# A change to a kernel

A Trainium2 kernel in raw Bass for eight cores. Each change is traced through the code before it is run; then its result is given, and at the end why.

## The inputs

From the reference program:

~~~python
kernel_name = 'mk_prb_d1_jaxref_r4_2d4126'
~~~

The reference program's inputs, by name, type and shape, before any split over the cores:

~~~text
L0_attn_x: float32 [8, 512, 256]
L0_attn_W_q: float32 [256, 256]
L0_attn_b_q: float32 [256]
L0_attn_W_k: float32 [256, 256]
L0_attn_b_k: float32 [256]
L0_attn_W_v: float32 [256, 256]
L0_attn_b_v: float32 [256]
L0_attn_W_o: float32 [256, 256]
L0_attn_b_o: float32 [256]
L0_attn_rel_k_table: float32 [5, 16]
L0_attn_rel_v_table: float32 [5, 16]
L0_ffn_W_r: float32 [256, 256]
L0_ffn_W_k: float32 [256, 256]
L0_ffn_W_v: float32 [256, 256]
L0_ffn_mu_r: float32 [256]
L0_ffn_mu_k: float32 [256]
~~~

## The kernel

This version passes the check below. Parts that the changes do not touch are left out, as marked.

~~~python
from contextlib import ExitStack
import numpy as np
import concourse.bass as bass
from concourse import mybir
F32 = mybir.dt.float32
F16 = mybir.dt.float16
ALU = mybir.AluOpType
AX = mybir.AxisListType
ACT = mybir.ActivationFunctionType
CORES = 8
P = 128
SEQ, E = 512, 256
HEADS, HD = 16, 16
CH = E // P
TB = SEQ // P
GROUP = 4
NG = HEADS // GROUP
PAIRS = HEADS // 2
SCALE = 0.25
M_UNIT = 64.0
TWO_UNITS = float(np.full(2, M_UNIT, np.float16).view(np.float32)[0])
MASKED = -1e30
EPS = 1e-5
M_ROW = 3 * HD
APART = 64
KEY_AT = [768, 0, 512, 384]
HEAD_COLS = 1280
STACK_ROWS = 64
SETS = [(pair, 1) for pair in range(PAIRS)]
SET_OF = list(range(PAIRS))
EARLY_SETS = 2
SHIFT = 112
(B_Q, B_K, B_V, REL_0, REL_1, REL_2, MU_R, MU_K, REL_V0) = range(0, 18, 2)
COLS = 18
WARM_UP = 12
STEPS = 64
LAST = 128
FILLS = [[(0, 0)], [(3, 384), (1, 0)], [(2, 0)]]
PV_ORDER = [0, 1, 3, 2]
POOL_ORDER = [
    ("low", 0, 0), ("prod", 0, 0), ("prod", 0, 1), ("low", 0, 1), ("low", 1, 0), ("low", 1, 1), ("prod", 1, 0),
    ("prod", 1, 1), ("sides", 0), ("residual", 0), ("residual", 1), ("mask", 0, 0), ("mask", 0, 1), ("mask", 0, 3),
    ("sides", 1), ("mask", 0, 2), ("near", 0, 0), ("near", 0, 1), ("mask", 1, 0), ("mask", 1, 1), ("mask", 1, 3),
    ("near", 0, 2), ("near", 1, 0), ("mask", 1, 2), ("mask", 2, 0), ("mask", 2, 1), ("mask", 2, 3), ("mask", 2, 2),
    ("near", 0, 3), ("mask", 3, 0), ("mask", 3, 1), ("near", 1, 1), ("near", 1, 2), ("near", 1, 3), ("mask", 3, 3),
    ("mask", 3, 2), ("near", 2, 0), ("mask", 4, 0), ("near", 2, 1), ("mask", 4, 1), ("near", 2, 2), ("mask", 4, 3),
# ... lines 47 to 50 left out
SP_ORDER = [
# ... lines 52 to 57 left out
PE_AT = {
# ... lines 59 to 73 left out
    71: [("pv", 3, 0), ("pv", 3, 1)], 72: [("pv", 3, 3), ("pv", 3, 2)], 73: [("o", 0), ("heads", 3)],
    74: [("o", 1), ("yT", 1, 0)], 75: [("yT", 1, 1), ("o", 2)], 76: [("o", 3)],
}
ACT_AT = {
    1: [("take_k_near", 1)], 3: [("take_k", 1)], 4: [("mask_pair", 2)], 5: [("take_q", 1)],
    9: [("relu", 0), ("mask_pair", 3)], 11: [("v", 0)], 13: [("band", 0)], 16: [("relu", 1)], 17: [("m_row", 0)],
    19: [("m_row", 1)], 21: [("v", 1)], 23: [("exp", 0, 0)], 24: [("exp", 0, 1)], 26: [("exp", 0, 2), ("exp", 0, 3)],
    28: [("exp", 0, 4)], 29: [("band", 1)], 30: [("tanh", 0)], 31: [("exp", 1, 0)], 32: [("m_row", 2), ("exp", 1, 1)],
# ... lines 82 to 85 left out
    55: [("exp", 4, 3)], 56: [("exp", 4, 4), ("exp", 5, 0)], 57: [("band_exp", 2), ("exp", 5, 1)], 58: [("m_row", 6)],
    59: [("oT", 1)], 60: [("exp", 5, 2)], 61: [("exp", 5, 3)], 62: [("exp", 5, 4)], 64: [("exp", 6, 0)],
    65: [("m_row", 7), ("exp", 6, 1)], 66: [("band_exp", 3)], 67: [("exp", 6, 2)], 68: [("exp", 6, 3)],
    69: [("exp", 6, 4), ("yT", 0)], 70: [("exp", 7, 0)], 71: [("exp", 7, 1)], 72: [("oT", 2)], 73: [("exp", 7, 2)],
    74: [("exp", 7, 3)], 75: [("exp", 7, 4)], 79: [("oT", 3)], 84: [("yT", 1)],
}
DVE_AT = {
    11: [("square", 0)], 13: [("beside", 0, 0)], 14: [("beside", 0, 1)], 16: [("settle", 0), ("settle", 1)],
    19: [("square", 1)], 30: [("shift", 0), ("settle", 2)], 32: [("settle", 3)], 34: [("shift", 1)], 38: [("beside", 1, 0)],
    42: [("beside", 1, 1)], 44: [("settle", 4), ("ffn", 0)], 49: [("settle", 5), ("denom", 0)], 50: [("invert", 0)],
    55: [("shift", 2), ("settle", 6)], 56: [("ffn", 1)], 64: [("denom", 1), ("settle", 7)],
    65: [("shift", 3), ("normalise", 0)], 66: [("invert", 1), ("normalise", 1)], 67: [("denom", 2), ("invert", 2)],
    68: [("normalise", 2), ("denom", 3)], 69: [("invert", 3), ("normalise", 3)], 70: [("yT_end",), ("out", 0)],
    71: [("out", 1)],
}
def mixer_block(nc, x, w_qk_in, w_rest_in, cols_in_dram, rows_in_dram, out):
    with ExitStack() as ctx:
        def sb(name, shape, dt=F32):
            return ctx.enter_context(nc.sbuf_tensor(name, shape, dt))
        def sem(name):
            return ctx.enter_context(nc.semaphore(name))
# ... lines 107 to 123 left out
        k_own_bias, k_prev_bias = sb("k_own_bias", [P, CH]), sb("k_prev_bias", [P, CH])
        rest_r, rest_k = sb("rest_r", [P, CH]), sb("rest_k", [P, CH])
        v_bias = sb("v_bias", [P, CH])
# ... lines 127 to 135 left out
        split_q = [nc.dram_tensor(f"split_q{c}", (2 * P, SEQ), F16, kind="Internal").ap() for c in range(CH)]
        split_k = [nc.dram_tensor(f"split_k{c}", (2 * P, SEQ), F16, kind="Internal").ap() for c in range(CH)]
        band = [sb(f"band{c}", [P, 2 * 8 * TB + 1])[:, 1:].rearrange("p (a h t) -> p a h t", a=2, h=8) for c in range(CH)]
        beside = [sb(f"beside{c}", [P, 8, TB]) for c in range(CH)]
# ... lines 140 to 148 left out
        v0 = sb("v0", [P, TB, HEADS, 2 * HD])
        v_own, v_next, v_prev = (sb(n, [P, TB, E]) for n in ("v_own", "v_next", "v_prev"))
        oT = [sb(f"oT{g}", [P, SEQ]) for g in range(NG)]
        denom, inv = ([sb(f"{n}{g}", [P, TB, GROUP]) for g in range(NG)] for n in ("denom", "inv"))
        num = [sb(f"num{g}", [P, TB * GROUP * HD + 1])[:, 1:].rearrange("p (t h d) -> p t h d", h=GROUP, d=HD) for g in range(NG)]
        y = xn
        yT = sb("yT", [P, CH, SEQ])
        dx, xr, xk = (sb(n, [P, CH, SEQ]) for n in ("dx", "xr", "xk"))
# ... lines 157 to 159 left out
        result = w_sum
        probs = [sb(f"probs{i}", [P, GROUP, HEAD_COLS]) for i in (1, 0)][::-1]
        qf, kf = sb("qf", [P, CH, SEQ]), sb("kf", [P, CH, SEQ])
        k_own, k_prev = sb("k_own", [P, CH, SEQ]), sb("k_prev", [P, CH, SEQ])
        band_prod = sb("band_prod", [P, CH, 2, SEQ])
        def psum(name, *shape):
            return ctx.enter_context(nc.psum_tensor(name, [P, *shape], F32))
        bank = [psum(f"bank{i}", SEQ) for i in range(3)]
        fill_banks = psum("fill_banks", 3, SEQ)
        bank += [fill_banks[:, i, :] for i in range(3)] + [psum(f"bank{i}", SEQ) for i in (6, 7)]
        max_bank, fill_bank, o_bank, turn = bank[0:3], bank[3:6], bank[6], bank[7]
        xn_bank = {(0, 0): bank[6], (1, 0): bank[7], (0, 1): bank[3], (1, 1): bank[1]}
        proj_bank = {(0, 0): bank[4], (1, 0): bank[5], (0, 1): bank[6], (1, 1): bank[7]}
        ffn_k_bank, gate_bank, ffn_v_bank, attn_bank, y_bank = (
            (o_bank, o_bank), (o_bank, o_bank), (turn, turn), (bank[1], bank[2]), (bank[3], turn))
# ... lines 175 to 178 left out
        warm_ready, ident_ready, consts_ready, cols_ready, rows_ready = (
            sem(n) for n in ("warm_ready", "ident_ready", "consts_ready", "cols_ready", "rows_ready"))
# ... lines 181 to 183 left out
        proj_made = [sem("k_made"), sem("q_made")]
        kh_made, kf_made, qf_made, qh_made, q_masked, q_masked_act = (
            sem(n) for n in ("kh_made", "kf_made", "qf_made", "qh_made", "q_masked", "q_masked_act"))
        k_near_made = sem("k_near_made")
        low_made, split_stored, stack_loaded = [sem("k_low_made"), sem("q_low_made")], [], []
        for c in range(CH):
            split_stored.append([sem(f"stored_{n}{c}") for n in ("kh", "qh", "kl", "ql")])
            stack_loaded.append(sem(f"stack_loaded{c}"))
        prod_made, pairs_summed, band_taken, beside_made = (
            sem(n) for n in ("prod_made", "pairs_summed", "band_taken", "beside_made"))
        max_scored = [sem("first_max_scored"), sem("second_max_scored")]
        max_taken, m_rounded, m_turned, m_copied, band_shifted, band_exped = (
            sem(n) for n in ("max_taken", "m_rounded", "m_turned", "m_copied", "band_shifted",
                             "band_exped"))
        m_row = [sem(f"m_row{s}") for s in range(len(SETS))]
        v_made, v_taken, v_sides_made, v_shifted = (
            sem(n) for n in ("v_made", "v_taken", "v_sides_made", "v_shifted"))
        scored = [sem("first_scored"), sem("second_scored")]
        probs_made, probs_masked, o_added, o_taken = (
            sem(n) for n in ("probs_made", "probs_masked", "o_added", "o_taken"))
# ... lines 204 to 206 left out
        y_turned, yT_stored, yT_end_stored, attn_made, summed = (
            sem(n) for n in ("y_turned", "yT_stored", "yT_end_stored", "attn_made", "summed"))
        dx_made, xk_made, xr_made, ffn_k_made, relu_made, squared, gate_made, tanh_made = (
            sem(n) for n in ("dx_made", "xk_made", "xr_made", "ffn_k_made", "relu_made", "squared", "gate_made",
                             "tanh_made"))
# ... lines 212 to 214 left out
        def heads_of(s):
            first, n = SETS[s]
            return 2 * first, 2 * (first + n)
        def in_chunk(s):
            lo, hi = heads_of(s)
            return lo // 8, slice(lo % 8, lo % 8 + hi - lo)
        block = ctx.enter_context(nc.Block())
        @block.sync
        def _(sp):
# ... lines 224 to 235 left out
            def store(c, n):
                src, dst, ready, value = ((kh, split_k, kh_made, c + 1), (qh, split_q, qh_made, c + 1),
                                          (kl, split_k, low_made[0], c + 1), (ql, split_q, low_made[1], c + 1))[n]
                half = n // 2
                sp.wait_ge(ready, value)
                sp.dma_start(dst[c].rearrange("(r l i) t -> l r i t", l=2, i=4)[half], src[:, c, :]).then_inc(split_stored[c][n], 16)
            def load(c, part, b):
                stored, stack, src, slab = (((0,), k_stack, split_k, 0), ((1, 3), q_stack, split_q, 0),
                                            ((1,), q_stack, split_q, 2), ((2,), k_stack, split_k, 2))[part]
                sp.wait_ge(stack_ends, 2)
                for n in stored:
                    sp.wait_ge(split_stored[c][n], 16)
                halves = src[c].rearrange("(b e l i) t -> l b e (i t)", b=2, l=2, i=4)
                rows = (halves[0, b].unsqueeze(1).to_broadcast([HD, 2, 4 * SEQ]),
                        src[c].rearrange("(b r i) t -> b r (i t)", b=2, i=4)[b], halves[0, b], halves[1, b])[part]
                at, height = APART * b + HD * slab, (2 * HD, 2 * HD, HD, HD)[part]
                sp.dma_start(stack[at:at + height, 4 * c:4 * c + 4, :].rearrange("p i t -> p (i t)"),
                             rows).then_inc(stack_loaded[c], 16)
            def store_m(s):
                sp.wait_ge(m_copied, s + 1)
                sp.dma_start(q_stack[M_ROW::APART, s, :].rearrange("b (t q) -> b t q", q=P),
                             mT[s][:, :]).then_inc(m_row[s], 16)
            def shift(n):
                if n == 0:
                    sp.wait_ge(v_sides_made, 2)
                    sp.wait_ge(consts_ready, 5)
                dst, src = ((v_prev[1:SHIFT + 1, :, :], v_next[0:SHIFT, :, :]), (v_prev[SHIFT + 1:P, :, :], v_next[SHIFT:P - 1, :, :]),
                            (v_prev[0:1, 1:TB, :], v_next[P - 1:P, 0:TB - 1, :]))[n]
                sp.dma_start(dst, src).then_inc(v_shifted, 16)
            jobs = dict(store=store, load=load, m=store_m, shift=shift)
            for job, *args in SP_ORDER:
                jobs[job](*args)
            out_rows = out.rearrange("(t p) e -> p t e", p=P)
            for j in range(2):
                sp.wait_ge(summed, j + 1)
                sp.dma_start(out_rows[:, 2 * j:2 * j + 2, :], result[:, 2 * j:2 * j + 2, :]).then_inc(out_stored, 16)
            sp.wait_ge(out_stored, 32)
        @block.gpsimd
        def _(pool):
# ... lines 275 to 299 left out
            nc.gpsimd.memset(v_prev[0:1, 0, :], 0.0).then_inc(consts_ready, 1)
            pool.wait_ge(consts_ready, 5)
            pool.wait_ge(rows_in, 16)
            for dst, r in ((rel_v_own, 2), (rel_v_prev, 1)):
                nc.gpsimd.tensor_tensor(dst[:, :], rel_v_all[:, r, :], rel_v_all[:, 0, :],
                                        ALU.subtract).then_inc(rows_ready, 1)
            pool.wait_ge(cols_ready, 6)
            pool.wait_ge(rows_ready, 2)
            def low_half(c, n):
                whole, high, low, made, high_made = ((kf, kh, kl, kf_made, kh_made), (qf, qh, ql, qf_made, qh_made))[n]
                pool.wait_ge(made, c + 1)
                pool.wait_ge(high_made, c + 1)
                nc.gpsimd.tensor_tensor(low[:, c, :], whole[:, c, :], high[:, c, :], ALU.subtract).then_inc(low_made[n], 1)
            def band_product(c, a):
                pool.wait_ge(k_near_made, 2 * c + 1 + a)
                pool.wait_ge(qf_made, c + 1)
                if a == 0:
                    made = nc.gpsimd.tensor_tensor(band_prod[:, c, 0, :], k_own[:, c, :], qf[:, c, :], ALU.mult)
                else:
                    made = nc.gpsimd.tensor_tensor(band_prod[:, c, 1, 1:SEQ], k_prev[:, c, 0:SEQ - 1], qf[:, c, 1:SEQ], ALU.mult)
                made.then_inc(prod_made, 1)
            def value_sides(n):
                dst, rel = ((v_next, rel_v_prev), (v_own, rel_v_own))[n]
                wide = [P, TB * HEADS, HD]
                pool.wait_ge(v_taken, 2)
                nc.gpsimd.tensor_tensor(dst[:, :, :].rearrange("p t (h d) -> p (t h) d", d=HD),
                                        v0[:, :, :, 0:HD].rearrange("p t h d -> p (t h) d"),
                                        rel[:, :].unsqueeze(1).to_broadcast(wide), ALU.add).then_inc(v_sides_made, 2)
            def mask(pair, j):
                pool.wait_ge(probs_made, 5 * pair + (2, 4, 5, 4)[j])
                width = P if j == TB - 1 else P + 1
                part = probs[pair // 2 % 2][:, 2 * (pair % 2):2 * (pair % 2) + 2, KEY_AT[j]:KEY_AT[j] + width]
                nc.gpsimd.affine_select(out=part, in_=part, compare_op=ALU.is_ge, fill=0.0, base=-2,
                                        pattern=[[0, 2], [1, width]], channel_multiplier=-1).then_inc(probs_masked, 1)
            def near_values(g, step):
# ... lines 335 to 340 left out
                if step == 0:
                    pool.wait_ge(band_exped, g + 1)
                    nc.gpsimd.tensor_tensor(band_sum[g][:, :, :], own_e, prev_e, ALU.add).then_inc(band_step, 1)
                elif step == 1:
                    pool.wait_ge(v_sides_made, 4)
                    if g > 0:
                        pool.wait_ge(band_values, g)
                    nc.gpsimd.tensor_tensor(band_a[:, :, :, :], own, own_e.rearrange("p h t -> p t h").unsqueeze(3).to_broadcast(wide),
                                            ALU.mult).then_inc(band_step, 1)
                elif step == 2:
                    pool.wait_ge(v_shifted, 48)
                    nc.gpsimd.tensor_tensor(band_b[:, :, :, :], prev, prev_e.rearrange("p h t -> p t h").unsqueeze(3).to_broadcast(wide),
                                            ALU.mult).then_inc(band_step, 1)
                else:
                    pool.wait_ge(band_step, 3 * g + 3)
                    nc.gpsimd.tensor_tensor(band_v[g][:, :, :, :], band_a[:, :, :, :], band_b[:, :, :, :],
                                            ALU.add).then_inc(band_values, 1)
            def residual(j):
                w = slice(2 * j, 2 * j + 2)
                nc.gpsimd.tensor_tensor(w_sum[:, w, :], x_nat[:, w, :], b_o_all.unsqueeze(1).to_broadcast([P, 2, E]),
                                        ALU.add).then_inc(residual_made, 1)
            def add_ffn(j):
                w = slice(2 * j, 2 * j + 2)
                pool.wait_ge(ffn_taken, j + 1)
                pool.wait_ge(residual_made, j + 1)
                nc.gpsimd.tensor_tensor(w_sum[:, w, :], w_sum[:, w, :], gate[:, w, :], ALU.add).then_inc(ffn_added, 1)
            jobs = dict(low=low_half, prod=band_product, sides=value_sides, mask=mask, near=near_values, residual=residual,
                        add_ffn=add_ffn)
            for job, *args in POOL_ORDER:
                jobs[job](*args)
        @block.scalar
        def _(act):
            nc.scalar.dma_start(cols[:, :], cols_in_dram).then_inc(cols_in, 16)
            act.wait_ge(warm_ready, 3)
            nc.scalar.activation(table_of_sqrt[:, :], eps_col[:, :], ACT.Sqrt)
            for j in range(2):
                act.wait_ge(aggr_made, j + 1)
                nc.scalar.activation(root[:, 2 * j:2 * j + 2], mean_var[:, 2 * j:2 * j + 2, 1], ACT.Sqrt,
                                     bias=eps_col[:, 0:1]).then_inc(roots_made, 1)
            nc.scalar.activation(table_of_exp[:, :], eps_col[:, :], ACT.Exp)
            for j in range(2):
                act.wait_ge(xn_turned, j + 1)
                at = 1 + 2 * P * j
                nc.scalar.activation(xf[:, 0, at:at + 2 * P], xn_bank[0, j][:, 0:2 * P], ACT.Copy).then_inc(xf_act, 1)
            def take_k(c):
                act.wait_ge(proj_made[0], c + 1)
                act.wait_ge(cols_ready, 6)
                for dst, made in ((kh, kh_made), (kf, kf_made)):
                    nc.scalar.activation(dst[:, c, :], proj_bank[0, c][:, :], ACT.Identity,
                                         bias=k_bias[:, c:c + 1]).then_inc(made, 1)
            def take_k_near(c):
                act.wait_ge(proj_made[0], c + 1)
                act.wait_ge(cols_ready, 6)
                for dst, bias in ((k_own, k_own_bias), (k_prev, k_prev_bias)):
                    nc.scalar.activation(dst[:, c, :], proj_bank[0, c][:, :], ACT.Identity,
                                         bias=bias[:, c:c + 1]).then_inc(k_near_made, 1)
            def take_q(c):
                act.wait_ge(proj_made[1], c + 1)
                act.wait_ge(cols_in, 16)
                for dst, made in ((qh, qh_made), (qf, qf_made)):
                    nc.scalar.activation(dst[:, c, :], proj_bank[1, c][:, :], ACT.Identity,
                                         bias=cols[:, B_Q + c:B_Q + c + 1]).then_inc(made, 1)
            def take_band(c):
                act.wait_ge(pairs_summed, c + 1)
                nc.scalar.activation(band[c][:, :, :, :].rearrange("p a h t -> p (a h) t"),
                                     turn[:, 0:2 * 8 * TB].rearrange("p (t a h) -> p (a h) t", a=2, h=8), ACT.Copy).then_inc(band_taken, 1)
            def mask_pair(i):
                nc.scalar.activation(q_pair[:, i, :], qh[:, 0, :], ACT.Copy, scale=pair_ones[:, i:i + 1]).then_inc(q_masked_act, 1)
            def take_v(j):
                act.wait_ge(v_made, j + 1)
                nc.scalar.activation(v0[:, 2 * j:2 * j + 2, :, 0:HD], fill_bank[j][:, :].rearrange("p (t h d) -> p t h d", t=2, d=HD),
                                     ACT.Copy).then_inc(v_taken, 1)
            def take_m(s):
                lo, hi = heads_of(s)
                act.wait_ge(m_turned, s + 1)
                nc.scalar.activation(mT[s][:, :], turn[0:(hi - lo) * TB, 0:P // 2].bitcast(F16), ACT.Copy).then_inc(m_copied, 1)
                if s < EARLY_SETS:
                    act.wait_ge(m_copied, s + 1)
                    nc.scalar.dma_start(q_stack[M_ROW::APART, s, :].rearrange("b (t q) -> b t q", q=P),
                                        mT[s][:, :]).then_inc(m_row[s], 16)
            def exp_band(g):
                hs = slice(GROUP * g, GROUP * (g + 1))
                act.wait_ge(band_shifted, g + 1)
                nc.scalar.activation(band_exp[:, :, hs, :], band_arg[:, :, hs, :], ACT.Exp, scale=SCALE).then_inc(band_exped, 1)
            def take_oT(g):
                act.wait_ge(o_added, g + 1)
                nc.scalar.activation(oT[g][:, :], o_bank[:, :], ACT.Copy).then_inc(o_taken, 1)
            def take_yT(c):
                act.wait_ge(y_turned, 2 + c)
                tokens = slice(0, SEQ // (1 + c))
                nc.scalar.activation(yT[:, c, tokens], y_bank[1 - c][:, tokens], ACT.Identity, bias=v_bias[:, c:c + 1]).then_inc(yT_stored, 1)
            def relu(c):
                act.wait_ge(ffn_k_made, c + 1)
                nc.scalar.activation(ffn_act[:, c, :], ffn_k_bank[c][:, :], ACT.Relu, scale=0.5).then_inc(relu_made, 1)
            def tanh(j):
                act.wait_ge(gate_made, j + 1)
                nc.scalar.activation(gate[:, 2 * j:2 * j + 2, :].rearrange("p t n -> p (t n)"), gate_bank[j][:, :],
                                     ACT.Tanh, scale=0.5).then_inc(tanh_made, 1)
            def exp_fill(pair, f):
                g, first = pair // 2, 2 * (pair % 2)
                if f == 0 and pair % 2 == 0 and g >= 2:
                    act.wait_ge(o_added, g - 1)
                if f == 4:
                    act.wait_ge(scored[0], 3 * pair + 3)
                    act.wait_ge(scored[1], 3 * pair + 3)
                    dst = probs[g % 2][:, first:first + 2, KEY_AT[2]:KEY_AT[2] + 2 * P]
                    src = fill_banks[:, 1:3, 0:2 * P]
                else:
                    b, j = f % 2, f // 2
                    act.wait_ge(scored[b], 3 * pair + 1 + j)
                    dst, src = probs[g % 2][:, first + b, KEY_AT[j]:KEY_AT[j] + SEQ], fill_bank[f % 3][:, :]
                nc.scalar.activation(dst, src, ACT.Exp, scale=SCALE).then_inc(probs_made, 1)
            jobs = dict(take_k=take_k, take_k_near=take_k_near, take_q=take_q, band=take_band, mask_pair=mask_pair, v=take_v, m_row=take_m,
                        band_exp=exp_band, exp=exp_fill, oT=take_oT, yT=take_yT, relu=relu, tanh=tanh)
            take_q(0)
            take_k(0)
            take_k_near(0)
            act.wait_ge(ones_ready, 2)
            act.wait_ge(qh_made, 1)
            mask_pair(1)
            for n in range(LAST):
# ... lines 462 to 464 left out
        def _(dve):
            dve.wait_ge(ident_ready, 2)
            by_channel = ident[:, :].rearrange("p (b d i) -> p i b d", b=2, i=4)
            nc.vector.tensor_reduce(head_ones[:, :].rearrange("p (i b) -> p i b", b=2), by_channel, AX.X, ALU.add).then_inc(ones_ready, 1)
            nc.vector.tensor_reduce(pair_ones[:, :], by_channel, AX.XY, ALU.add).then_inc(ones_ready, 1)
            for j in range(2):
# ... lines 471 to 490 left out
            def mix(c, dst, rest, made):
                dve.wait_ge(dx_made, c + 1)
                nc.vector.scalar_tensor_tensor(dst[:, c, :], dx[:, c, :], rest[:, c:c + 1], xf[:, c, 1:SEQ + 1], ALU.mult,
                                               ALU.add).then_inc(made, 1)
            dve.wait_ge(xf_act, 2)
            dve.wait_ge(xf_dve, 2)
            for c in range(CH):
                nc.vector.tensor_tensor(dx[:, c, :], xf[:, c, 0:SEQ], xf[:, c, 1:SEQ + 1], ALU.subtract).then_inc(dx_made, 1)
            dve.wait_ge(cols_ready, 6)
            for c in range(CH):
                mix(c, xk, rest_k, xk_made)
            dve.wait_ge(ones_ready, 2)
            dve.wait_ge(qh_made, 1)
            nc.vector.tensor_scalar(q_pair[:, 0, :], qh[:, 0, :], pair_ones[:, 0:1], None, ALU.mult).then_inc(q_masked, 1)
            for c in range(CH):
                mix(c, xr, rest_r, xr_made)
            def near_max(c, step):
                if step == 0:
                    dve.wait_ge(band_taken, c + 1)
                    made = nc.vector.tensor_tensor(beside[c][:, :, :], band[c][:, 0, :, :], band[c][:, 1, :, :], ALU.max)
                else:
                    dve.wait_ge(beside_made, 2 * c + 1)
                    made = nc.vector.tensor_scalar(beside[c][:, :, :], beside[c][:, :, :], -1.0 / M_UNIT, None, ALU.mult)
                made.then_inc(beside_made, 1)
            def settle(s):
                c, eight = in_chunk(s)
                first, n = SETS[s]
                dve.wait_ge(max_taken, 8 * (first + n))
                dve.wait_ge(beside_made, 2 * c + 2)
                nc.vector.scalar_tensor_tensor(m16[s][:, :, :], mx[s][:, :, :], -1.0 / M_UNIT,
                                               beside[c][:, eight, :],
                                               ALU.mult, ALU.min).then_inc(m_rounded, 1)
            def shift_band(g):
                first = GROUP * g % 8
                dve.wait_ge(m_rounded, 2 * g + 2)
                units = m16_all[:, GROUP * g:GROUP * (g + 1), :].unsqueeze(1).to_broadcast([P, 2, GROUP, TB])
                nc.vector.scalar_tensor_tensor(band_arg[:, :, GROUP * g:GROUP * (g + 1), :], units, M_UNIT,
                                               band[g // 2][:, :, first:first + GROUP, :],
                                               ALU.mult, ALU.add).then_inc(band_shifted, 1)
            def take_heads(g):
                src = turn[:, :].rearrange("p (t h d) -> p t h d", t=TB, h=GROUP)
                dve.wait_ge(heads_turned, g + 1)
                dve.wait_ge(band_values, g + 1)
                nc.vector.tensor_tensor(denom[g][:, :, :], src[:, :, :, HD], band_sum[g][:, :, :].rearrange("p h t -> p t h"),
                                        ALU.add).then_inc(denom_made, 1)
                nc.vector.tensor_tensor(num[g][:, :, :, :], src[:, :, :, 0:HD], band_v[g][:, :, :, :],
                                        ALU.add).then_inc(heads_taken, 1)
            def invert(g):
                dve.wait_ge(denom_made, g + 1)
                nc.vector.reciprocal(inv[g][:, :, :], denom[g][:, :, :]).then_inc(inv_made, 1)
            def normalise(g):
                dve.wait_ge(inv_made, g + 1)
                dve.wait_ge(heads_taken, g + 1)
                nc.vector.tensor_tensor(y[:, :, GROUP * g * HD:GROUP * (g + 1) * HD].rearrange("p t (h d) -> p t h d", d=HD),
                                        num[g][:, :, :, :], inv[g][:, :, :].unsqueeze(3).to_broadcast([P, TB, GROUP, HD]),
                                        ALU.mult).then_inc(y_made, 1)
            def take_yT_end():
                dve.wait_ge(y_turned, 4)
                tokens = slice(SEQ // 2, SEQ)
                nc.vector.tensor_scalar(yT[:, 1, tokens], turn[:, tokens], v_bias[:, 1:2], None, ALU.add).then_inc(yT_end_stored, 1)
            def square(c):
                dve.wait_ge(relu_made, c + 1)
                nc.vector.scalar_tensor_tensor(ffn_act[:, c, :], ffn_k_bank[c][:, :], 0.0, ffn_act[:, c, :], ALU.max,
                                               ALU.mult).then_inc(squared, 1)
            def take_ffn(j):
                dve.wait_ge(ffn_v_made, j + 1)
                dve.wait_ge(tanh_made, j + 1)
                half = gate[:, 2 * j:2 * j + 2, :].rearrange("p t n -> p (t n)")
                nc.vector.scalar_tensor_tensor(half, half, 1.0, ffn_v_bank[j][:, :], ALU.add, ALU.mult).then_inc(ffn_taken, 1)
            def take_out(j):
                dve.wait_ge(attn_made, j + 1)
                dve.wait_ge(ffn_added, j + 1)
                w = slice(2 * j, 2 * j + 2)
                nc.vector.tensor_tensor(result[:, w, :].rearrange("p t n -> p (t n)"), attn_bank[j][:, :],
                                        w_sum[:, w, :].rearrange("p t n -> p (t n)"), ALU.add).then_inc(summed, 1)
            jobs = dict(beside=near_max, settle=settle, shift=shift_band, denom=take_heads, invert=invert,
                        normalise=normalise, yT_end=take_yT_end, square=square, ffn=take_ffn, out=take_out)
            for n in range(LAST):
                if n < STEPS:
                    pair, b, qb = n // 8, n % 2, TB - 1 - n % 8 // 2
# ... lines 571 to 573 left out
                    nc.vector.tensor_tensor_reduce(out=max_bank[n % 3][:, 0:width], in0=max_bank[n % 3][:, 0:width],
                                                   in1=key_mask[:, SEQ - width:SEQ], scale=1.0, scalar=MASKED,
                                                   op0=ALU.add, op1=ALU.max,
                                                   accum_out=mx[s][:, 2 * (pair - SETS[s][0]) + b, qb:qb + 1]).then_inc(max_taken, 1)
                for job, *args in DVE_AT.get(n, ()):
                    jobs[job](*args)
        @block.tensor
        def _(pe):
# ... lines 582 to 594 left out
            for j in range(2):
                pe.wait_ge(xf_act, j + 1)
                pe.wait_ge(xf_dve, j + 1)
                for n in (1, 0):
# ... lines 599 to 604 left out
                    if j == 1:
                        last.then_inc(proj_made[n], 1)
            def project(n, c, ci):
                last = nc.tensor.matmul(proj_bank[n, c][:, :], w_qk[:, n, ci, P * c:P * (c + 1)], xf[:, ci, 1:SEQ + 1],
                                        start=(ci == 0), stop=(ci == CH - 1))
                if ci == CH - 1:
                    last.then_inc(proj_made[n], 1)
            def values(i):
                t, ci = i // CH, i % CH
                if i == 0:
                    pe.wait_ge(w_in[2], 16)
                    pe.wait_ge(k_near_made, 2)
                    pe.wait_ge(qf_made, 1)
                last = nc.tensor.matmul(fill_bank[t // 2][:, E * (t % 2):E * (t % 2 + 1)], xf[:, ci, 1 + P * t:1 + P * (t + 1)],
                                        w_v[:, ci, :], start=(ci == 0), stop=(ci == CH - 1))
                if i % 4 == 3:
                    last.then_inc(v_made, 1)
            def sum_pairs(c, t):
                if t == 0:
                    pe.wait_ge(prod_made, 2 * c + 2)
                    pe.wait_ge(consts_ready, 3)
                    pe.wait_ge(ones_ready, 2)
                    pe.wait_ge(*TURN_FREE["pairs", c])
                for a in range(2):
                    at = 8 * (2 * t + a)
                    last = nc.tensor.matmul(turn[:, at:at + 8], band_prod[:, c, a, P * t:P * (t + 1)], head_ones[:, 0:8],
                                            start=True, stop=True)
                if t == TB - 1:
                    last.then_inc(pairs_summed, 1)
            TURN_FREE = {
# ... lines 635 to 640 left out
            def turn_m(s):
                n = SETS[s][1]
                pe.wait_ge(m_rounded, s + 1)
                pe.wait_ge(*TURN_FREE["m", s])
                if s == 0:
                    pe.wait_ge(ident_ready, 3)
                nc.tensor.transpose(turn[0:2 * n * TB, 0:P // 2].bitcast(F16), m16[s][:, :, :].rearrange("p h t -> p (h t)"),
                                    ident16[:, :]).then_inc(m_turned, 1)
            def turn_heads(g):
                pe.wait_ge(o_taken, g + 1)
                pe.wait_ge(*TURN_FREE["heads", g])
                for t in range(TB):
                    last = nc.tensor.transpose(turn[:, P * t:P * (t + 1)], oT[g][:, P * t:P * (t + 1)], ident[:, :])
                last.then_inc(heads_turned, 1)
            def turn_y(c, j):
                pe.wait_ge(y_made, 2 * c + 2)
                if c == 1 and j == 0:
                    pe.wait_ge(probs_made, 5 * PAIRS - 1)
                else:
                    pe.wait_ge(*TURN_FREE["y", c])
                for t in (2 * j, 2 * j + 1):
                    last = nc.tensor.transpose((y_bank[0] if c == 1 and j == 0 else turn)[:, P * t:P * (t + 1)],
                                               y[:, t, P * c:P * (c + 1)], ident[:, :])
                last.then_inc(y_turned, 1)
            def ffn_keys(c, ci):
                if ci == 0:
                    pe.wait_ge(kf_made, CH)
                    pe.wait_ge(*((k_near_made, 4) if c == 0 else (squared, 1)))
                    pe.wait_ge(xk_made, CH)
                    pe.wait_ge(w_in[3], 16)
                last = nc.tensor.matmul(ffn_k_bank[c][:, :], w_rest[:, 1, ci, P * c:P * (c + 1)], xk[:, ci, :],
                                        start=(ci == 0), stop=(ci == CH - 1))
                if ci == CH - 1:
                    last.then_inc(ffn_k_made, 1)
            def gates(i):
                t, ci = i // CH, i % CH
                if i == 0:
                    pe.wait_ge(xr_made, CH)
                    pe.wait_ge(squared, 2)
                if i == 4:
                    pe.wait_ge(tanh_made, 1)
                last = nc.tensor.matmul(gate_bank[t // 2][:, E * (t % 2):E * (t % 2 + 1)],
                                        xr[:, ci, P * t:P * (t + 1)], w_rest[:, 2, ci, :], start=(ci == 0), stop=(ci == CH - 1))
                if i % 4 == 3:
                    last.then_inc(gate_made, 1)
            def ffn_values(i):
                t, ci = i // CH, i % CH
                if i == 0:
                    pe.wait_ge(squared, 2)
                if i % 4 == 0:
                    pe.wait_ge(*TURN_FREE["ffn_v", i // 4])
                last = nc.tensor.matmul(ffn_v_bank[t // 2][:, E * (t % 2):E * (t % 2 + 1)],
                                        ffn_act[:, ci, P * t:P * (t + 1)], w_rest[:, 3, ci, :], start=(ci == 0), stop=(ci == CH - 1))
                if i % 4 == 3:
                    last.then_inc(ffn_v_made, 1)
# ... lines 696 to 727 left out
            def fill(pair, f):
# ... lines 729 to 735 left out
                for j, col in FILLS[f]:
                    for b in range(2):
# ... lines 738 to 741 left out
                        if (j, col) == FILLS[f][-1]:
                            last.then_inc(scored[b], 1)
            def weigh_values(g, j):
                pe.wait_ge(probs_masked, 8 * g + 5 + PV_ORDER.index(j))
                if j == PV_ORDER[0]:
                    if g == 0:
                        pe.wait_ge(tanh_made, 2)
                        pe.wait_ge(consts_ready, 4)
                    else:
                        pe.wait_ge(o_taken, g)
                for i in range(GROUP):
                    last = nc.tensor.matmul(o_bank[32 * i:32 * (i + 1), P * j:SEQ], v0[:, j, GROUP * g + i, :],
                                            probs[g % 2][:, i, KEY_AT[j]:KEY_AT[j] + SEQ - P * j], start=(j == PV_ORDER[0]),
                                            stop=(j == PV_ORDER[-1]), skip_group_check=True)
                if j == PV_ORDER[-1]:
                    last.then_inc(o_added, 1)
            jobs = dict(proj=project, v=values, pairs=sum_pairs, m=turn_m, heads=turn_heads, yT=turn_y,
                        fill=fill, pv=weigh_values, ffn_k=ffn_keys, gate=gates, ffn_v=ffn_values, o=project_out)
# ... lines 760 to 764 left out
def kernel(L0_attn_x, L0_attn_W_q, L0_attn_b_q, L0_attn_W_k, L0_attn_b_k, L0_attn_W_v, L0_attn_b_v, L0_attn_W_o,
# ... lines 766 to 769 left out
    def by_channel(w):
        return np.asarray(w).reshape(CH, P, E).transpose(1, 0, 2)
    def column(v):
        return np.asarray(v).reshape(CH, P).T
# ... lines 774 to 777 left out
    rel_k = [np.tile(np.asarray(L0_attn_rel_k_table)[r], HEADS)[apart] for r in range(3)]
    cols = np.concatenate([column(v) for v in (np.asarray(L0_attn_b_q)[apart], np.asarray(L0_attn_b_k)[apart], L0_attn_b_v, *rel_k, L0_ffn_mu_r, L0_ffn_mu_k,
                                              np.tile(np.asarray(L0_attn_rel_v_table)[0], HEADS))], axis=1)
# ... lines 781 to 785 left out
    args = [nc.dram_tensor("x_dram", (SEQ, E), F32, kind="ExternalInput").ap()]
    args += [nc.dram_tensor(n, a.shape, F32, kind="ExternalInput").ap() for n, a in shared.items()]
    args.append(nc.dram_tensor("out_dram", (SEQ, E), F32, kind="ExternalOutput").ap())
# ... lines 789 to 793 left out
~~~

## The check

Each version is built for the chip and then run in the instruction-level simulator with its race detector on. The run must end, and the outputs must be finite and agree with the reference within bounds. A version can fail by a data race, a semaphore race, a deadlock, NaN or inf, wrong values, a read of memory that it has not written, or a refusal by the build. The simulator fills memory that was never written with NaN and refuses most reads of bytes that still belong to an earlier tile.

## Change 1, to the kernel above

~~~diff
--- before.py
+++ after.py
@@ -38,9 +38,9 @@
 FILLS = [[(0, 0)], [(3, 384), (1, 0)], [(2, 0)]]
 PV_ORDER = [0, 1, 3, 2]
 POOL_ORDER = [
-    ("low", 0, 0), ("prod", 0, 0), ("prod", 0, 1), ("low", 0, 1), ("low", 1, 0), ("low", 1, 1), ("prod", 1, 0),
-    ("prod", 1, 1), ("sides", 0), ("residual", 0), ("residual", 1), ("mask", 0, 0), ("mask", 0, 1), ("mask", 0, 3),
-    ("sides", 1), ("mask", 0, 2), ("near", 0, 0), ("near", 0, 1), ("mask", 1, 0), ("mask", 1, 1), ("mask", 1, 3),
+    ("low", 0, 0), ("low", 0, 1), ("low", 1, 0), ("low", 1, 1),
+    ("sides", 0, 0), ("sides", 0, 1), ("sides", 0, 2), ("sides", 0, 3), ("residual", 0), ("residual", 1), ("mask", 0, 0), ("mask", 0, 1), ("mask", 0, 3),
+    ("sides", 1, 0), ("sides", 1, 1), ("sides", 1, 2), ("sides", 1, 3), ("mask", 0, 2), ("near", 0, 0), ("near", 0, 1), ("mask", 1, 0), ("mask", 1, 1), ("mask", 1, 3),
     ("near", 0, 2), ("near", 1, 0), ("mask", 1, 2), ("mask", 2, 0), ("mask", 2, 1), ("mask", 2, 3), ("mask", 2, 2),
     ("near", 0, 3), ("mask", 3, 0), ("mask", 3, 1), ("near", 1, 1), ("near", 1, 2), ("near", 1, 3), ("mask", 3, 3),
     ("mask", 3, 2), ("near", 2, 0), ("mask", 4, 0), ("near", 2, 1), ("mask", 4, 1), ("near", 2, 2), ("mask", 4, 3),
@@ -74,8 +74,7 @@
     71: [("pv", 3, 0), ("pv", 3, 1)], 72: [("pv", 3, 3), ("pv", 3, 2)], 73: [("o", 0), ("heads", 3)],
     74: [("o", 1), ("yT", 1, 0)], 75: [("yT", 1, 1), ("o", 2)], 76: [("o", 3)],
 }
-ACT_AT = {
-    1: [("take_k_near", 1)], 3: [("take_k", 1)], 4: [("mask_pair", 2)], 5: [("take_q", 1)],
+ACT_AT = { 3: [("take_k", 1)], 4: [("mask_pair", 2)], 5: [("take_q", 1)],
     9: [("relu", 0), ("mask_pair", 3)], 11: [("v", 0)], 13: [("band", 0)], 16: [("relu", 1)], 17: [("m_row", 0)],
     19: [("m_row", 1)], 21: [("v", 1)], 23: [("exp", 0, 0)], 24: [("exp", 0, 1)], 26: [("exp", 0, 2), ("exp", 0, 3)],
     28: [("exp", 0, 4)], 29: [("band", 1)], 30: [("tanh", 0)], 31: [("exp", 1, 0)], 32: [("m_row", 2), ("exp", 1, 1)],
@@ -86,17 +85,23 @@
     55: [("exp", 4, 3)], 56: [("exp", 4, 4), ("exp", 5, 0)], 57: [("band_exp", 2), ("exp", 5, 1)], 58: [("m_row", 6)],
     59: [("oT", 1)], 60: [("exp", 5, 2)], 61: [("exp", 5, 3)], 62: [("exp", 5, 4)], 64: [("exp", 6, 0)],
     65: [("m_row", 7), ("exp", 6, 1)], 66: [("band_exp", 3)], 67: [("exp", 6, 2)], 68: [("exp", 6, 3)],
-    69: [("exp", 6, 4), ("yT", 0)], 70: [("exp", 7, 0)], 71: [("exp", 7, 1)], 72: [("oT", 2)], 73: [("exp", 7, 2)],
-    74: [("exp", 7, 3)], 75: [("exp", 7, 4)], 79: [("oT", 3)], 84: [("yT", 1)],
+    69: [("exp", 6, 4)], 70: [("exp", 7, 0)], 71: [("exp", 7, 1)], 73: [("exp", 7, 2)],
+    74: [("exp", 7, 3)], 75: [("exp", 7, 4)], 84: [("yT",)],
 }
 DVE_AT = {
     11: [("square", 0)], 13: [("beside", 0, 0)], 14: [("beside", 0, 1)], 16: [("settle", 0), ("settle", 1)],
     19: [("square", 1)], 30: [("shift", 0), ("settle", 2)], 32: [("settle", 3)], 34: [("shift", 1)], 38: [("beside", 1, 0)],
     42: [("beside", 1, 1)], 44: [("settle", 4), ("ffn", 0)], 49: [("settle", 5), ("denom", 0)], 50: [("invert", 0)],
     55: [("shift", 2), ("settle", 6)], 56: [("ffn", 1)], 64: [("denom", 1), ("settle", 7)],
-    65: [("shift", 3), ("normalise", 0)], 66: [("invert", 1), ("normalise", 1)], 67: [("denom", 2), ("invert", 2)],
-    68: [("normalise", 2), ("denom", 3)], 69: [("invert", 3), ("normalise", 3)], 70: [("yT_end",), ("out", 0)],
+    65: [("shift", 3), ("normalise", 0)], 66: [("invert", 1), ("normalise", 1)], 67: [("first_yT",), ("oT", 2), ("denom", 2), ("invert", 2)],
+    68: [("normalise", 2), ("oT", 3), ("denom", 3)], 69: [("invert", 3), ("normalise", 3)], 70: [("yT_end",), ("out", 0)],
     71: [("out", 1)],
+    1: [("prod", 0, 0)],
+    2: [("prod", 0, 1)],
+    7: [("prod", 1, 0)],
+    8: [("prod", 1, 1)],
+    3: [("xr", 0)],
+    4: [("xr", 1)],
 }
 def mixer_block(nc, x, w_qk_in, w_rest_in, cols_in_dram, rows_in_dram, out):
     with ExitStack() as ctx:
@@ -160,7 +165,6 @@
         result = w_sum
         probs = [sb(f"probs{i}", [P, GROUP, HEAD_COLS]) for i in (1, 0)][::-1]
         qf, kf = sb("qf", [P, CH, SEQ]), sb("kf", [P, CH, SEQ])
-        k_own, k_prev = sb("k_own", [P, CH, SEQ]), sb("k_prev", [P, CH, SEQ])
         band_prod = sb("band_prod", [P, CH, 2, SEQ])
         def psum(name, *shape):
             return ctx.enter_context(nc.psum_tensor(name, [P, *shape], F32))
@@ -168,6 +172,7 @@
         fill_banks = psum("fill_banks", 3, SEQ)
         bank += [fill_banks[:, i, :] for i in range(3)] + [psum(f"bank{i}", SEQ) for i in (6, 7)]
         max_bank, fill_bank, o_bank, turn = bank[0:3], bank[3:6], bank[6], bank[7]
+        value_bank = (o_bank, o_bank, o_bank, max_bank[0])
         xn_bank = {(0, 0): bank[6], (1, 0): bank[7], (0, 1): bank[3], (1, 1): bank[1]}
         proj_bank = {(0, 0): bank[4], (1, 0): bank[5], (0, 1): bank[6], (1, 1): bank[7]}
         ffn_k_bank, gate_bank, ffn_v_bank, attn_bank, y_bank = (
@@ -184,7 +189,6 @@
         proj_made = [sem("k_made"), sem("q_made")]
         kh_made, kf_made, qf_made, qh_made, q_masked, q_masked_act = (
             sem(n) for n in ("kh_made", "kf_made", "qf_made", "qh_made", "q_masked", "q_masked_act"))
-        k_near_made = sem("k_near_made")
         low_made, split_stored, stack_loaded = [sem("k_low_made"), sem("q_low_made")], [], []
         for c in range(CH):
             split_stored.append([sem(f"stored_{n}{c}") for n in ("kh", "qh", "kl", "ql")])
@@ -196,8 +200,8 @@
             sem(n) for n in ("max_taken", "m_rounded", "m_turned", "m_copied", "band_shifted",
                              "band_exped"))
         m_row = [sem(f"m_row{s}") for s in range(len(SETS))]
-        v_made, v_taken, v_sides_made, v_shifted = (
-            sem(n) for n in ("v_made", "v_taken", "v_sides_made", "v_shifted"))
+        v_made, v_taken, v_shifted = (sem(n) for n in ("v_made", "v_taken", "v_shifted"))
+        v_made_wide = [sem("v_next_made"), sem("v_own_made")]
         scored = [sem("first_scored"), sem("second_scored")]
         probs_made, probs_masked, o_added, o_taken = (
             sem(n) for n in ("probs_made", "probs_masked", "o_added", "o_taken"))
@@ -257,7 +261,7 @@
                              mT[s][:, :]).then_inc(m_row[s], 16)
             def shift(n):
                 if n == 0:
-                    sp.wait_ge(v_sides_made, 2)
+                    sp.wait_ge(v_made_wide[0], TB)
                     sp.wait_ge(consts_ready, 5)
                 dst, src = ((v_prev[1:SHIFT + 1, :, :], v_next[0:SHIFT, :, :]), (v_prev[SHIFT + 1:P, :, :], v_next[SHIFT:P - 1, :, :]),
                             (v_prev[0:1, 1:TB, :], v_next[P - 1:P, 0:TB - 1, :]))[n]
@@ -310,21 +314,11 @@
                 pool.wait_ge(made, c + 1)
                 pool.wait_ge(high_made, c + 1)
                 nc.gpsimd.tensor_tensor(low[:, c, :], whole[:, c, :], high[:, c, :], ALU.subtract).then_inc(low_made[n], 1)
-            def band_product(c, a):
-                pool.wait_ge(k_near_made, 2 * c + 1 + a)
-                pool.wait_ge(qf_made, c + 1)
-                if a == 0:
-                    made = nc.gpsimd.tensor_tensor(band_prod[:, c, 0, :], k_own[:, c, :], qf[:, c, :], ALU.mult)
-                else:
-                    made = nc.gpsimd.tensor_tensor(band_prod[:, c, 1, 1:SEQ], k_prev[:, c, 0:SEQ - 1], qf[:, c, 1:SEQ], ALU.mult)
-                made.then_inc(prod_made, 1)
-            def value_sides(n):
+            def value_sides(n, t):
                 dst, rel = ((v_next, rel_v_prev), (v_own, rel_v_own))[n]
-                wide = [P, TB * HEADS, HD]
-                pool.wait_ge(v_taken, 2)
-                nc.gpsimd.tensor_tensor(dst[:, :, :].rearrange("p t (h d) -> p (t h) d", d=HD),
-                                        v0[:, :, :, 0:HD].rearrange("p t h d -> p (t h) d"),
-                                        rel[:, :].unsqueeze(1).to_broadcast(wide), ALU.add).then_inc(v_sides_made, 2)
+                pool.wait_ge(v_taken, t // 2 + 1)
+                nc.gpsimd.tensor_tensor(dst[:, t, :].rearrange("p (h d) -> p h d", d=HD), v0[:, t, :, 0:HD],
+                                        rel[:, :].unsqueeze(1).to_broadcast([P, HEADS, HD]), ALU.add).then_inc(v_made_wide[n], 1)
             def mask(pair, j):
                 pool.wait_ge(probs_made, 5 * pair + (2, 4, 5, 4)[j])
                 width = P if j == TB - 1 else P + 1
@@ -342,7 +336,7 @@
                     pool.wait_ge(band_exped, g + 1)
                     nc.gpsimd.tensor_tensor(band_sum[g][:, :, :], own_e, prev_e, ALU.add).then_inc(band_step, 1)
                 elif step == 1:
-                    pool.wait_ge(v_sides_made, 4)
+                    pool.wait_ge(v_made_wide[1], TB)
                     if g > 0:
                         pool.wait_ge(band_values, g)
                     nc.gpsimd.tensor_tensor(band_a[:, :, :, :], own, own_e.rearrange("p h t -> p t h").unsqueeze(3).to_broadcast(wide),
@@ -364,7 +358,7 @@
                 pool.wait_ge(ffn_taken, j + 1)
                 pool.wait_ge(residual_made, j + 1)
                 nc.gpsimd.tensor_tensor(w_sum[:, w, :], w_sum[:, w, :], gate[:, w, :], ALU.add).then_inc(ffn_added, 1)
-            jobs = dict(low=low_half, prod=band_product, sides=value_sides, mask=mask, near=near_values, residual=residual,
+            jobs = dict(low=low_half, sides=value_sides, mask=mask, near=near_values, residual=residual,
                         add_ffn=add_ffn)
             for job, *args in POOL_ORDER:
                 jobs[job](*args)
@@ -388,12 +382,6 @@
                 for dst, made in ((kh, kh_made), (kf, kf_made)):
                     nc.scalar.activation(dst[:, c, :], proj_bank[0, c][:, :], ACT.Identity,
                                          bias=k_bias[:, c:c + 1]).then_inc(made, 1)
-            def take_k_near(c):
-                act.wait_ge(proj_made[0], c + 1)
-                act.wait_ge(cols_ready, 6)
-                for dst, bias in ((k_own, k_own_bias), (k_prev, k_prev_bias)):
-                    nc.scalar.activation(dst[:, c, :], proj_bank[0, c][:, :], ACT.Identity,
-                                         bias=bias[:, c:c + 1]).then_inc(k_near_made, 1)
             def take_q(c):
                 act.wait_ge(proj_made[1], c + 1)
                 act.wait_ge(cols_in, 16)
@@ -424,11 +412,11 @@
                 nc.scalar.activation(band_exp[:, :, hs, :], band_arg[:, :, hs, :], ACT.Exp, scale=SCALE).then_inc(band_exped, 1)
             def take_oT(g):
                 act.wait_ge(o_added, g + 1)
-                nc.scalar.activation(oT[g][:, :], o_bank[:, :], ACT.Copy).then_inc(o_taken, 1)
-            def take_yT(c):
-                act.wait_ge(y_turned, 2 + c)
-                tokens = slice(0, SEQ // (1 + c))
-                nc.scalar.activation(yT[:, c, tokens], y_bank[1 - c][:, tokens], ACT.Identity, bias=v_bias[:, c:c + 1]).then_inc(yT_stored, 1)
+                nc.scalar.activation(oT[g][:, :], value_bank[g][:, :], ACT.Copy).then_inc(o_taken, 1)
+            def take_yT():
+                act.wait_ge(y_turned, 3)
+                tokens = slice(0, SEQ // 2)
+                nc.scalar.activation(yT[:, 1, tokens], y_bank[0][:, tokens], ACT.Identity, bias=v_bias[:, 1:2]).then_inc(yT_stored, 1)
             def relu(c):
                 act.wait_ge(ffn_k_made, c + 1)
                 nc.scalar.activation(ffn_act[:, c, :], ffn_k_bank[c][:, :], ACT.Relu, scale=0.5).then_inc(relu_made, 1)
@@ -450,11 +438,10 @@
                     act.wait_ge(scored[b], 3 * pair + 1 + j)
                     dst, src = probs[g % 2][:, first + b, KEY_AT[j]:KEY_AT[j] + SEQ], fill_bank[f % 3][:, :]
                 nc.scalar.activation(dst, src, ACT.Exp, scale=SCALE).then_inc(probs_made, 1)
-            jobs = dict(take_k=take_k, take_k_near=take_k_near, take_q=take_q, band=take_band, mask_pair=mask_pair, v=take_v, m_row=take_m,
+            jobs = dict(take_k=take_k, take_q=take_q, band=take_band, mask_pair=mask_pair, v=take_v, m_row=take_m,
                         band_exp=exp_band, exp=exp_fill, oT=take_oT, yT=take_yT, relu=relu, tanh=tanh)
             take_q(0)
             take_k(0)
-            take_k_near(0)
             act.wait_ge(ones_ready, 2)
             act.wait_ge(qh_made, 1)
             mask_pair(1)
@@ -502,8 +489,13 @@
             dve.wait_ge(ones_ready, 2)
             dve.wait_ge(qh_made, 1)
             nc.vector.tensor_scalar(q_pair[:, 0, :], qh[:, 0, :], pair_ones[:, 0:1], None, ALU.mult).then_inc(q_masked, 1)
-            for c in range(CH):
-                mix(c, xr, rest_r, xr_made)
+            def band_product(c, a):
+                dve.wait_ge(proj_made[0], c + 1)
+                dve.wait_ge(qf_made, c + 1)
+                dve.wait_ge(consts_ready, 3)
+                bias = (k_own_bias, k_prev_bias)[a]
+                nc.vector.scalar_tensor_tensor(band_prod[:, c, a, a:SEQ], proj_bank[0, c][:, 0:SEQ - a], bias[:, c:c + 1],
+                                               qf[:, c, a:SEQ], ALU.add, ALU.mult).then_inc(prod_made, 1)
             def near_max(c, step):
                 if step == 0:
                     dve.wait_ge(band_taken, c + 1)
@@ -544,6 +536,12 @@
                 nc.vector.tensor_tensor(y[:, :, GROUP * g * HD:GROUP * (g + 1) * HD].rearrange("p t (h d) -> p t h d", d=HD),
                                         num[g][:, :, :, :], inv[g][:, :, :].unsqueeze(3).to_broadcast([P, TB, GROUP, HD]),
                                         ALU.mult).then_inc(y_made, 1)
+            def take_oT(g):
+                dve.wait_ge(o_added, g + 1)
+                nc.vector.tensor_copy(oT[g][:, :], value_bank[g][:, :]).then_inc(o_taken, 1)
+            def take_first_yT():
+                dve.wait_ge(y_turned, 2)
+                nc.vector.tensor_scalar(yT[:, 0, :], turn[:, :], v_bias[:, 0:1], None, ALU.add).then_inc(yT_stored, 1)
             def take_yT_end():
                 dve.wait_ge(y_turned, 4)
                 tokens = slice(SEQ // 2, SEQ)
@@ -563,8 +561,8 @@
                 w = slice(2 * j, 2 * j + 2)
                 nc.vector.tensor_tensor(result[:, w, :].rearrange("p t n -> p (t n)"), attn_bank[j][:, :],
                                         w_sum[:, w, :].rearrange("p t n -> p (t n)"), ALU.add).then_inc(summed, 1)
-            jobs = dict(beside=near_max, settle=settle, shift=shift_band, denom=take_heads, invert=invert,
-                        normalise=normalise, yT_end=take_yT_end, square=square, ffn=take_ffn, out=take_out)
+            jobs = dict(prod=band_product, xr=lambda c: mix(c, xr, rest_r, xr_made), beside=near_max, settle=settle, shift=shift_band, denom=take_heads, invert=invert,
+                        normalise=normalise, yT_end=take_yT_end, oT=take_oT, first_yT=take_first_yT, square=square, ffn=take_ffn, out=take_out)
             for n in range(LAST):
                 if n < STEPS:
                     pair, b, qb = n // 8, n % 2, TB - 1 - n % 8 // 2
@@ -613,8 +611,8 @@
                 t, ci = i // CH, i % CH
                 if i == 0:
                     pe.wait_ge(w_in[2], 16)
-                    pe.wait_ge(k_near_made, 2)
-                    pe.wait_ge(qf_made, 1)
+                    pe.wait_ge(kf_made, 1)
+                    pe.wait_ge(prod_made, 2)
                 last = nc.tensor.matmul(fill_bank[t // 2][:, E * (t % 2):E * (t % 2 + 1)], xf[:, ci, 1 + P * t:1 + P * (t + 1)],
                                         w_v[:, ci, :], start=(ci == 0), stop=(ci == CH - 1))
                 if i % 4 == 3:
@@ -665,7 +663,7 @@
             def ffn_keys(c, ci):
                 if ci == 0:
                     pe.wait_ge(kf_made, CH)
-                    pe.wait_ge(*((k_near_made, 4) if c == 0 else (squared, 1)))
+                    pe.wait_ge(*((prod_made, 4) if c == 0 else (squared, 1)))
                     pe.wait_ge(xk_made, CH)
                     pe.wait_ge(w_in[3], 16)
                 last = nc.tensor.matmul(ffn_k_bank[c][:, :], w_rest[:, 1, ci, P * c:P * (c + 1)], xk[:, ci, :],
@@ -747,10 +745,12 @@
                     if g == 0:
                         pe.wait_ge(tanh_made, 2)
                         pe.wait_ge(consts_ready, 4)
+                    elif g == NG - 1:
+                        pe.wait_ge(max_taken, STEPS)
                     else:
                         pe.wait_ge(o_taken, g)
                 for i in range(GROUP):
-                    last = nc.tensor.matmul(o_bank[32 * i:32 * (i + 1), P * j:SEQ], v0[:, j, GROUP * g + i, :],
+                    last = nc.tensor.matmul(value_bank[g][32 * i:32 * (i + 1), P * j:SEQ], v0[:, j, GROUP * g + i, :],
                                             probs[g % 2][:, i, KEY_AT[j]:KEY_AT[j] + SEQ - P * j], start=(j == PV_ORDER[0]),
                                             stop=(j == PV_ORDER[-1]), skip_group_check=True)
                 if j == PV_ORDER[-1]:
~~~

### Trace

1. The diff, hunk by hunk.
- `POOL_ORDER`: the four `prod` jobs go; `sides` becomes eight jobs `(n, t)`.
- `ACT_AT`: `take_k_near` 1, `yT` 0, `oT` 2 and `oT` 3 go; `yT` takes no argument.
- `DVE_AT`: gains `first_yT`, `oT` 2, `oT` 3, four `prod` jobs and two `xr` jobs.
- Buffers: `k_own` and `k_prev` go; `value_bank = (o_bank, o_bank, o_bank, max_bank[0])` arrives.
- Semaphores: `k_near_made` and `v_sides_made` go; `v_made_wide` brings two.
- SP `shift` and Pool `near_values` wait on `v_made_wide` at `TB`.
- Pool `band_product` moves to DVE and reads `proj_bank[0, c]`.
- ACT `take_oT` reads `value_bank[g]`; `take_yT` keeps only c=1, first half.
- DVE: `mix` for `xr` moves into the loop.
- PE: `values` and `ffn_keys` wait on `prod_made`; `weigh_values` writes `value_bank[g]`, and g=3 waits `max_taken, STEPS`.

2. Pool sides. `value_sides(n, t)` waits `v_taken, t // 2 + 1`: t=0 needs 1, t=3 needs 2. ACT's `take_v(0)` fills `v0[:, 0:2]` and `take_v(1)` fills `v0[:, 2:4]`, so each t is covered. The shapes are [P, 16, 16] for destination, source and broadcast `rel`. Each job adds 1 to `v_made_wide[n]`, so four trips reach `TB` = 4. SP `shift(0)` waits for all four `v_next` slices, and `near` step 1 waits for all four `v_own` slices. Nothing else increments either semaphore, so neither wait can pass on a partial set.

3. Operands of the DVE product: `scalar_tensor_tensor(band_prod[:, c, a, a:SEQ], proj_bank[0, c][:, 0:SEQ - a], bias[:, c:c + 1], qf[:, c, a:SEQ], ALU.add, ALU.mult)`. One tensor input is PSUM and the other SBUF, which meets the Trainium skill's page "PSUM — Partial Sum Buffer": at most one tensor input from PSUM per VectorE instruction. The result is (k + bias)·q. For a=1, k at 0..510 meets q at 1..511, as the removed Pool code had it; column 0 of plane 1 is not written, as before. The biases are covered by DVE's `dve.wait_ge(cols_ready, 6)` ahead of the loop, and `qf` by `qf_made, c + 1`.

4. Can PE overwrite the projection while DVE still needs it? `proj_bank[0, 0]` is bank 4, which is `fill_bank[1]`. `values(0)` waits `kf_made` 1 and `prod_made` 2; the DVE jobs run (0,0), (0,1), (1,0), (1,1), so 2 means both bank 4 products are done. `proj_bank[0, 1]` is bank 6, the first `ffn_k_bank`; `ffn_keys(0, 0)` waits `kf_made` 2 and `prod_made` 4. The dropped `qf_made` 1 is carried by `prod_made`, since DVE waited on it. `sum_pairs(c)` still waits `prod_made` 2c+2. Every overwrite follows the reads.

5. Can ACT and DVE read one bank together? For c=1, ACT runs `take_k(1)` at 3 and `take_q(1)` at 5, and `qf_made` 2 comes after the bank 6 reads on a FIFO engine; ordered. For c=0, ACT runs `take_q(0)`, then `take_k(0)`, so `qf_made` 1 precedes the `kh` and `kf` reads of bank 4. The same PSUM page warns that two engines reading one bank and quadrant also collide. DVE's product follows `q_masked` and the reductions n=0 and n=1. Those reduce scores; whether the scores wait for `kh_made` is in the omitted `max_scores`. If they need `kh`, then two score matmuls and two 512-wide reductions lie between `kh` and the product, while only the `kf` activation remains on ACT. No printed semaphore orders that last pair. Both accesses only read, so bytes cannot change under either in a memory race; the exposure is a read-read bank overlap, unlikely in time. This stays a residual risk.

6. Does a PE wait precede work that DVE needs? `values(0)` needs DVE step 2, and `ffn_keys(0, 0)` needs DVE step 8, hence max scores 2 and 8 issued earlier on PE. `PE_AT` for these steps is left out. ACT takes `relu` 0 at 9 and `v` 0 at 11, and DVE takes `square` 0 at 11, which suits PE slots after those scores, but the printed lines do not settle it. DVE step 7 needs `qf_made` 2, from ACT step 5, which needs only PE's projections; those slots are also unseen. No cycle is shown.

7. `xr` at DVE steps 3 and 4. `mix` reads `dx`, `rest_r` and `xf`, all made before the loop. Its reader is `gates(0)`, waiting `xr_made, CH` and `squared` 2; `squared` 2 is DVE step 19, later than step 4. So the move adds no new dependency beyond an existing one.

8. DVE tail. Step 66 ends with `normalise` 1, giving `y_made` 2. Step 67: `first_yT` waits `y_turned` 2, `oT` 2 waits `o_added` 3, `denom` 2 waits `heads_turned` 3. Could PE hold `heads` 2 ahead of `yT` 0? Then `heads` 2 waits `o_taken` 3 behind `first_yT`, a cycle. In the passing ACT order `yT` 0 (69) preceded `oT` 2 (72), which would have formed the same cycle, so PE must turn y first. The printed PE slots 71 to 76 hold no `heads` 2, so it lies before `pv` 3. Step 68: `normalise` 2, then `oT` 3 waits `o_added` 4; PE's `pv` 3 at 71 and 72 needs no `o_taken` 3 and is followed by `heads` 3 waiting `o_taken` 4. The tail unwinds.

9. `o_taken` now has two incrementing engines. ACT gives 1 and 2. `pv` for g=2 waits `o_taken` 2 before `o_added` 3, and DVE's third increment waits for that; the fourth follows on DVE. `heads` 1 also takes 2 before `normalise` 1 can run at DVE step 66, so no early wait can be met by a later increment.

10. `yT_stored` likewise: DVE first, then ACT after `y_turned` 3, which needs `y_made` 4 from `normalise` 3, behind `first_yT` on DVE. PE has also already passed `heads` 2 into `turn`, the bank `first_yT` reads. The exact waits in `TURN_FREE` and `project_out` are left out. `first_yT` reads `turn[:, :]` with bias column 0, the former c=0 job; ACT's remaining job keeps bank 3 and column 1 for tokens 0..255, and `yT_end` takes 256..511.

11. `value_bank[3]` is bank 0. The last reduction, n=63, uses `max_bank[63 % 3]` = bank 0, and `max_taken` 64 covers it. `start` is set on j=0, whose output spans all 512 columns, so stale scores are replaced in each quadrant. `attn_bank` is banks 1 and 2 and `y_bank[0]` bank 3, so no printed user shares bank 0. `oT` 3 reads it after `o_added` 4, and o_bank for g=2 is left to DVE's `oT` 2.

12. Weighing: every moved producer keeps a matching wait, and no certain fault appears. The riskiest new access is DVE's read of `proj_bank[0, c]`, guarded against overwrite by `pe.wait_ge(prod_made, 2)` and `(prod_made, 4)`. What remains is the c=0 read-read overlap of step 5 and the unseen `PE_AT` slots of step 6. The forecast is a pass.

Verdict before the run: it passes the check (chance of passing: 77 in 100).

### Result

The version failed with a data race.

~~~text
PsumBankConflict: PSUM bank conflict (core 0): DVE READ(fill_banks) and the earlier Activation READ(fill_banks) both use PSUM bank 4, partitions 0-31, and nothing orders them: the earlier instruction is Activation instruction #11 and engine DVE is only synchronized with Activation instructions through #10.
Prior Instruction I-346 : ACT Activation out=[dt.float32@kf_set:[[1024, 128], [1, 512]]] in=[dt.float32@fill_banks_set+512:[[1536, 128], [1, 512]], dt.float32@k_bias_set:[[2, 128], [1, 1]], 1, 0] func=ActivationFunctionType.Identity  update:S[kf_made]++1
Current Instruction I-552 : DVE TensorScalarPtr wait:S[consts_ready]>=3 out=[dt.float32@band_prod_set:[[2048, 128], [1, 512]]] in=[dt.float32@fill_banks_set+512:[[1536, 128], [1, 512]], dt.float32@k_own_bias_set:[[2, 128], [1, 1]], dt.float32@qf_set:[[1024, 128], [1, 512]]] op0=AluOpType.add reverse0=False op1=AluOpType.mult reverse1=False apply_transpose=False is_tensor_scalar_addr=False is_scalar_tensor_tensor=True is_tensor_tensor_scan=False negate_second_output=False  update:S[prod_made]++1
~~~

## Trying a fix

Step 5 found it: Activation #11 is the `kf` read of bank 4 in `take_k(0)`, updating `kf_made`; DVE's product reads the same bank, synchronized only through #10. `band_product` needs a wait on `kf_made`, `c + 1`, which also covers bank 6.

~~~diff
--- before.py
+++ after.py
@@ -492,4 +492,5 @@
             def band_product(c, a):
                 dve.wait_ge(proj_made[0], c + 1)
+                dve.wait_ge(kf_made, c + 1)
                 dve.wait_ge(qf_made, c + 1)
                 dve.wait_ge(consts_ready, 3)
~~~

`kf_made` 1 comes from `take_k(0)`, before ACT's loop, and 2 from ACT step 3, before the `qf_made` 2 that DVE already awaits. Both reads of each bank are then ordered, and the wait should add no cycle. Only ACT raises the count. The remaining risk is a fault this one hid, in the moved tail or the unseen `PE_AT` and `TURN_FREE` lines. Chance of passing: 88 in 100.

The patched version deadlocked.

~~~text
DeadlockException: Deadlock detected!
simulate(): machine quiescent with 25 timeline(s) still parked — deadlock:
  core 0 I-132: parked on SemWait { wait: SyncWait { sync_type: semaphore, id: 166, ant_name: Some("v_next_made"), wait_mode: sem_ge_imm, wait_value: Some(4), wait_reg: None }, receive_overhead_ns: 0 }
  core 0 I-1341: parked on DeviceAcquire { device: Engine { engine: DVE, component: WAIT_STAGE }, role: OTHER, parts: DeviceParts { mask: 65535, mode: 0 } }
  core 0 I-203: parked on SemWait { wait: SyncWait { sync_type: semaphore, id: 164, ant_name: Some("v_taken"), wait_mode: sem_ge_imm, wait_value: Some(1), wait_reg: None }, receive_overhead_ns: 35 }
  core 0 I-205: parked on DeviceAcquire { device: Engine { engine: Pool, component: WAIT_STAGE }, role: OTHER, parts: DeviceParts { mask: 65535, mode: 0 } }
[cut]
~~~

### A second try, on top of the first

The bank 4 race is gone; a deadlock it hid now shows. SP waits for `v_next_made` 4, and I-203 for `v_taken` 1, which only Pool's `value_sides` asks. Pool passed `low` 1, 1, so `qf_made` and `kf_made` are 2. The list is cut before PE. DVE makes product 4 at step 8, after reduction 8; `ffn_keys(0, 0)` waits `prod_made` 4. Likely its left-out slot precedes score 8, so PE and DVE close a ring, and ACT's `relu` 0, `v` 0 and Pool wait behind it. `values(0)` has the same shape with `prod_made` 2. The `DVE_AT` entries 7 and 8 likely set this off; the old waits needed only ACT. Products must precede reductions whose scores PE issues later: c=0 before the loop, c=1 at step 3.

~~~diff
--- before.py
+++ after.py
@@ -97,9 +97,5 @@
     68: [("normalise", 2), ("oT", 3), ("denom", 3)], 69: [("invert", 3), ("normalise", 3)], 70: [("yT_end",), ("out", 0)],
     71: [("out", 1)],
-    1: [("prod", 0, 0)],
-    2: [("prod", 0, 1)],
-    7: [("prod", 1, 0)],
-    8: [("prod", 1, 1)],
-    3: [("xr", 0)],
+    3: [("prod", 1, 0), ("prod", 1, 1), ("xr", 0)],
     4: [("xr", 1)],
 }
@@ -498,4 +494,6 @@
                 nc.vector.scalar_tensor_tensor(band_prod[:, c, a, a:SEQ], proj_bank[0, c][:, 0:SEQ - a], bias[:, c:c + 1],
                                                qf[:, c, a:SEQ], ALU.add, ALU.mult).then_inc(prod_made, 1)
+            for a in range(2):
+                band_product(0, a)
             def near_max(c, step):
                 if step == 0:
~~~

The c=0 products need only `take_q(0)` and `take_k(0)`, both ahead of ACT's loop, so `values(0)` no longer depends on a reduction. The c=1 products follow reduction 3 rather than 7 and 8, and the order of `prod_made` stays. If PE places the c=1 projections too far behind its scores, or `ffn_keys` before score 3, a ring remains; the left-out `PE_AT` decides. The later tail is also untested. Chance of passing: 72 in 100.

The patched version passed the check.

The run confirms that the race and the deadlock are gone; the patched version was not run on a chip. The patch cures both and keeps the products on DVE. `proj_made[0]` is now a redundant wait. DVE gives up starting reductions 0 and 4 before the c=0 and c=1 products. The second try guessed at the left-out `PE_AT`: which PE wait closed the ring is unproven, and neither of its moves was tested alone. Its "need only `take_q(0)` and `take_k(0)`" is too narrow: the c=0 products also wait for `consts_ready` 3, which is not behind a reduction in any printed line.

## Why change 1 failed

The deciding rule for the first fault is in the message and in the Trainium skill's page "PSUM — Partial Sum Buffer": two engines may not access one bank and quadrant together, reads included. Before the change ACT alone read the projection banks here, through `take_k` and `take_k_near`, and Pool multiplied SBUF copies. The page measured wrong data and error status on overlap, so wrong data is to be expected on a chip when the two reads overlap (not run).

The second fault's rule is that engines run their queues in order, so a wait may not need a result that its own engine's later work makes possible. In `DVE_AT` a product at step n stands behind reduction n, which needs PE's score n. A PE job that awaits that product must therefore follow score n. The removed `k_near_made` came from ACT and did not stand behind DVE's reductions 2 and 8, which left PE free to place `values` and `ffn_keys` ahead of scores 2 and 8. That PE places at least one of them so is inferred: the printed part of the deadlock message does not show PE, and `PE_AT` for these steps is left out.

The trace in hindsight. Step 5 reached the unordered pair and then let it go. It wrote "No printed semaphore orders that last pair", which is exact, then argued that "Both accesses only read, so bytes cannot change" and called the overlap "unlikely in time". Neither closes it: the page cited in that same step says that colliding readers mostly get wrong data, and the check asks for an order, so a timing estimate counts for nothing.

Step 6 asked the right question about the deadlock. It derived that scores 2 and 8 had to be issued earlier on PE, then took comfort from ACT and DVE slots 9 and 11. Slot numbers of other engines do not place a PE job. "No cycle is shown" was true of the printed lines, but the condition stayed unproven and deserved more weight in the forecast.

Step 12 is false: "every moved producer keeps a matching wait" does not hold for DVE's product at c=0, and the guard it names, `prod_made` on PE, protects against overwriting and not against ACT. Its "no certain fault appears" falls too, and its pass forecast carried both faults as mere remaining risks. Step 4's overwrite argument and step 5's finding for c=1 do hold.

To carry over. When a change gives a second engine a read of a PSUM bank that another engine also reads, find a wait that orders the two engines' accesses, whichever comes first; that both only read, or seem unlikely to overlap, does not close the case. When it also moves a producer to another engine's queue, check that nothing ahead of it there needs work queued behind its consumer's wait.
